# A change to a kernel

A Trainium2 kernel in Tile for eight cores. Each change is traced through the code before it is run; then its result is given, and at the end why.

## The inputs

From the reference program:

~~~python
kernel_name = 'mk_decoder_preln_d1_seqx_r4_574ece'
~~~

The reference program's inputs, by name, type and shape, before any split over the cores:

~~~text
x: bfloat16 [32, 100, 512]
ctx_512: bfloat16 [32, 361, 128]
L0_attn_wq: bfloat16 [512, 16, 128]
L0_attn_wk: bfloat16 [512, 16, 128]
L0_attn_wv: bfloat16 [512, 16, 128]
L0_attn_wo: bfloat16 [16, 128, 512]
L0_attn_q_scale: bfloat16 [128]
L0_attn_k_scale: bfloat16 [128]
L0_xattn_Wq: bfloat16 [512, 512]
L0_xattn_Wkv_expand: bfloat16 [1024, 128]
L0_xattn_Wout: bfloat16 [512, 512]
L0_ffn_Wg: bfloat16 [1408, 512]
L0_ffn_Wu: bfloat16 [1408, 512]
L0_ffn_Wd: bfloat16 [512, 1408]
L0_ffn_Wr: bfloat16 [8, 512]
L0_ffn_Ag: bfloat16 [8, 16, 512]
L0_ffn_Bg: bfloat16 [8, 1408, 16]
L0_ffn_Au: bfloat16 [8, 16, 512]
L0_ffn_Bu: bfloat16 [8, 1408, 16]
L0_ffn_Ad: bfloat16 [8, 16, 1408]
L0_ffn_Bd: bfloat16 [8, 512, 16]
~~~

## The kernel

This version passes the check below.

~~~python
from contextlib import ExitStack
import concourse.bass as bass
import concourse.tile as tile
from concourse import mybir
from concourse.masks import make_identity
BF = mybir.dt.bfloat16
HF = mybir.dt.float16
F32 = mybir.dt.float32
U32 = mybir.dt.uint32
ACT = mybir.ActivationFunctionType
ALU = mybir.AluOpType
AX = mybir.AxisListType
NB = 4
T = 100
TT = NB * T
D = 512
KT = 4
H = 16
DFF = 1408
NI = 11
HT2 = 200
def input_shard_spec():
    return {
        "x": (("core_a", "core_b", "hbm"), None, None),
        "ctx_512": (("core_a", "core_b", "hbm"), None, None),
    }
class Sched:
    GAP = 0.13
    def __init__(self, slots):
        self.t = 0.0
        self.cur = 0.0
        self.eng = {"A": 0.0, "D": 0.0, "P": 0.0}
        self.slots = {k: [0.0] * n for k, n in slots.items()}
        self.held = {}
        self.ev = {}
        self.chains = []
    def add(self, bursts, ready=0.0, dense=False):
        self.chains.append([list(bursts), ready, dense])
    def post(self, e, d):
        st = max(self.eng[e], self.cur + self.GAP)
        self.eng[e] = self.cur = st + d
    def pick(self, da, dd):
        a = max(self.eng["A"], self.cur + self.GAP) + da
        d = max(self.eng["D"], self.cur + self.GAP) + dd
        e = "A" if a < d else "D"
        self.post(e, da if e == "A" else dd)
        return e
    def done(self, name):
        self.ev[name] = self.cur + self.GAP
    def free(self, key):
        tag, i = self.held.pop(key)
        self.slots[tag][i] = self.cur + self.GAP
    def hold(self, tag, key):
        self.held[key] = (tag, self.took[tag])
        del self.took[tag]
    def run(self):
        while self.chains:
            best = None
            for c in self.chains:
                fn, dur, tags, evs = c[0][0]
                at = c[1]
                for e in evs:
                    at = max(at, self.ev.get(e, 1e9))
                for tag in tags:
                    at = max(at, min(self.slots[tag]))
                if at <= self.t:
                    best = (c, self.t)
                    break
                if best is None or at < best[1]:
                    best = (c, at)
            c, at = best
            assert at < 1e8, ("stuck", [x[0][0][3] for x in self.chains])
            fn, dur, tags, evs = c[0].pop(0)
            self.t = at + dur
            self.cur = self.t
            self.took = {}
            for tag in tags:
                i = self.slots[tag].index(min(self.slots[tag]))
                self.slots[tag][i] = 1e9
                self.took[tag] = i
            self.rel = {}
            fn()
            for tag, i in self.took.items():
                self.slots[tag][i] = self.rel.get(tag, self.cur) + self.GAP
            c[1] = self.t if c[2] or self.cur == self.t else self.cur + self.GAP
            if not c[0]:
                self.chains.remove(c)
def win(b):
    return 128 if b < NB - 1 else T
def kernel(tc, ins, outs):
    nc = tc.nc
    ins = {k: v[tuple([slice(None)] * len(v.shape))] for k, v in ins.items()}
    out = outs[0][:, :, :]
    with ExitStack() as es:
        const = es.enter_context(tc.sbuf_pool(name="const", bufs=1))
        wts = es.enter_context(tc.sbuf_pool(name="wts", bufs=1))
        act = es.enter_context(tc.sbuf_pool(name="act", bufs=1))
        wk = es.enter_context(tc.sbuf_pool(name="wk", bufs=2))
        psum = es.enter_context(tc.psum_pool(name="psum", bufs=1))
        p1c = tc.sbuf_pool(name="p1", bufs=1)
        p1 = p1c.__enter__()
        NBUF = {"mm": 2, "rb": 2, "S": 2, "po": 2}
        def ps(tag, shape, dtype=F32):
            return psum.tile(shape, dtype, tag=tag, name="ps_" + tag, bufs=NBUF[tag])
        x_sb = act.tile([128, NB, D], BF, name="x_sb")
        for b in range(NB):
            nc.sync.dma_start(out=x_sb[:T, b, :], in_=ins["x"][b])
        wq, wk_, wv = [], [], []
        def load_qkv(hg, which):
            for lst, n in which:
                t = p1.tile([128, KT, 512], BF, name="w", tag="w" + n, bufs=4)
                src = ins["L0_attn_w" + n].rearrange("(k p) h d -> p k (h d)", p=128)
                nc.sync.dma_start(out=t[:], in_=src[:, :, hg * 512:(hg + 1) * 512])
                lst.append(t)
        load_qkv(0, ((wq, "q"), (wk_, "k"), (wv, "v")))
        qks = const.tile([128, 2], BF, name="qks")
        nc.scalar.dma_start(out=qks[:, 0:1], in_=ins["L0_attn_q_scale"].unsqueeze(1))
        nc.scalar.dma_start(out=qks[:, 1:2], in_=ins["L0_attn_k_scale"].unsqueeze(1))
        for hg in range(1, 4):
            load_qkv(hg, ((wq, "q"), (wk_, "k"), (wv, "v")))
        wo = wts.tile([128, H, D], BF, name="wo")
        for g in range(4):
            nc.sync.dma_start(out=wo[:, g * 4:g * 4 + 4, :],
                              in_=ins["L0_attn_wo"][g * 4:g * 4 + 4].rearrange("h d e -> d h e"))
        ctxT = act.tile([128, NB, 112], BF, name="ctxT")
        for b in range(NB):
            nc.sync.dma_start_transpose(out=ctxT[:, b:b + 1, :], in_=ins["ctx_512"][b, 0:112, :])
        wkvT = wts.tile([128, 1, 1024], BF, name="wkvT")
        nc.sync.dma_start_transpose(out=wkvT[:], in_=ins["L0_xattn_Wkv_expand"])
        wqT = wts.tile([128, KT, 512], BF, name="wqT")
        nc.sync.dma_start_transpose(out=wqT[:], in_=ins["L0_xattn_Wq"])
        woT = wts.tile([128, KT, 512], BF, name="woT")
        nc.sync.dma_start_transpose(out=woT[:], in_=ins["L0_xattn_Wout"])
        wrn = wk.tile([8, 512], BF, name="wrn", tag="wrn", bufs=1)
        nc.sync.dma_start(out=wrn[:], in_=ins["L0_ffn_Wr"])
        wgT = wts.tile([128, KT, DFF], BF, name="wgT")
        nc.sync.dma_start_transpose(out=wgT[:], in_=ins["L0_ffn_Wg"])
        wuT = wts.tile([128, KT, DFF], BF, name="wuT")
        nc.sync.dma_start_transpose(out=wuT[:], in_=ins["L0_ffn_Wu"])
        sqk = const.tile([128, 1], F32, name="sqk")
        nc.vector.tensor_tensor(out=sqk[:], in0=qks[:, 0:1], in1=qks[:, 1:2], op=ALU.mult)
        identb = const.tile([128, 128], BF, name="identb")
        make_identity(nc, identb[:])
        identh = const.tile([128, 128], HF, name="identh")
        nc.vector.tensor_copy(out=identh[:], in_=identb[:])
        ones128 = const.tile([128, 128], BF, name="ones128")
        nc.vector.memset(ones128[:], 1.0)
        maskz = const.tile([128, 4, T], F32, name="maskz")
        nc.gpsimd.memset(maskz[:], 0.0)
        maskb = const.tile([128, 4, T], HF, name="maskb")
        nc.gpsimd.affine_select(out=maskb[:], in_=maskz[:], pattern=[[0, 4], [-1, T]], compare_op=ALU.is_ge,
                                fill=-30000.0, base=0, channel_multiplier=1)
        eps6 = const.tile([128, 1], F32, name="eps6")
        nc.vector.memset(eps6[:], 1e-6)
        iota8 = const.tile([128, 8], F32, name="iota8")
        nc.gpsimd.iota(iota8[:], pattern=[[1, 8]], base=0, channel_multiplier=0, allow_small_or_imprecise_dtypes=True)
        mhalf = const.tile([128, 1], F32, name="mhalf")
        nc.vector.memset(mhalf[:], -0.5)
        nc.scalar.preload_act_table_set("natural_log_exp_and_others")
        es.enter_context(tc.manual_schedule(engines={mybir.EngineType.PE}))
        sc = Sched(NBUF)
        MM2, MM4, MM5, MM1 = 0.1025, 0.205, 0.263, 0.054
        def evac(out_, in_, da, dd):
            if sc.pick(da, dd) == "A":
                nc.scalar.copy(out=out_, in_=in_)
            else:
                nc.vector.tensor_copy(out=out_, in_=in_)
        def ln_apply(src_b):
            st = wk.tile([128, 6], F32, name="st", tag="st", bufs=4)
            nc.vector.bn_stats(out=st[:T], in_=src_b)
            mv = wk.tile([128, 2], F32, name="mv", tag="mv", bufs=4)
            nc.vector.bn_aggr(out=mv[:T], in_=st[:T])
            vv = wk.tile([128, 1], F32, name="vv", tag="vv", bufs=4)
            nc.vector.tensor_scalar(out=vv[:T], in0=mv[:T, 1:2], scalar1=1e-5, scalar2=None, op0=ALU.add)
            rs = wk.tile([128, 1], F32, name="rs", tag="rs", bufs=4)
            nc.gpsimd.tensor_tensor(out=rs[:T], in0=vv[:T], in1=mhalf[:T], op=ALU.pow)
            xn = wk.tile([128, D], HF, name="xn", tag="xn", bufs=3)
            nc.vector.tensor_scalar(out=xn[:T], in0=src_b, scalar1=mv[:T, 0:1], scalar2=rs[:T], op0=ALU.subtract,
                                    op1=ALU.mult)
            for e, d in (("D", 0.6), ("D", 0.3), ("P", 0.5), ("D", 0.55)):
                sc.post(e, d)
            return xn
        def ln_T(xn, dstT, b):
            pt = ps("po", [128, KT, T], HF)
            for k in range(KT):
                nc.tensor.transpose(pt[:, k, :], xn[:T, k * 128:(k + 1) * 128], identh[:T, :T])
            evac(dstT[:, :, b * T:(b + 1) * T], pt[:], 0.384, 0.273)
        xnT = p1.tile([128, KT, TT], HF, name="xnT")
        for b in range(NB):
            def f(b=b, xn=ln_apply(x_sb[:T, b, :])):
                ln_T(xn, xnT, b)
                sc.done(("xn", b))
            sc.add([(f, 0.33, ["po"], [])], 6.0 + 0.8 * b)
        oT = act.tile([128, H, TT], HF, name="oT")
        RW, HT, VS, RQ, SQ = {}, {}, {}, {}, {}
        def c_qk(s):
            h, hg = divmod(s, 4)
            c = slice(h * HT2, h * HT2 + HT2)
            bursts = []
            prev = [("S", s - 2, bb) for bb in range(2)] if s >= 2 else []
            for nm, w in (("q", wq[hg]), ("k", wk_[hg])):
                for jj in range(2):
                    def f(nm=nm, w=w, jj=jj):
                        if jj == 0:
                            RW[nm, s] = p1.tile([128, 4, HT2], HF, name="rw" + nm, tag="rw" + nm, bufs=2)
                            SQ[nm, s] = p1.tile([128, 4, HT2], BF, name="sq" + nm, tag="sq" + nm, bufs=2)
                        rw = RW[nm, s]
                        j2 = slice(2 * jj, 2 * jj + 2)
                        p = ps("mm", [128, 2, HT2])
                        for u in range(2):
                            j = 2 * jj + u
                            for k in range(KT):
                                nc.tensor.matmul(p[:, u, :], lhsT=w[:, k, j * 128:(j + 1) * 128], rhs=xnT[:, k, c],
                                                 start=(k == 0), stop=(k == KT - 1))
                        evac(rw[:, j2, :], p[:], 0.384, 0.48)
                        sc.rel["mm"] = sc.cur
                        nc.vector.tensor_tensor(out=SQ[nm, s][:, j2, :], in0=rw[:, j2, :], in1=rw[:, j2, :], op=ALU.mult)
                        sc.post("D", 0.28)
                        sc.done(("sq" + nm, s, jj))
                    bursts.append((f, 8 * MM2, ["mm"], prev + [("xn", 2 * h), ("xn", 2 * h + 1)] + [("w", hg, nm)]))
            return bursts
        def c_normq(s):
            def f():
                sst = ps("rb", [128, 2, 4])
                for bb in range(2):
                    for j in range(4):
                        w = 128 if bb == 0 else T
                        nc.tensor.matmul(sst[:w, bb, j:j + 1], lhsT=SQ["q", s][:, j, bb * T:bb * T + w],
                                         rhs=ones128[:, 0:1], start=True, stop=True)
                lq = wk.tile([128, 8], F32, name="lq", tag="lq")
                nc.scalar.activation(out=lq[:T], in_=sst[:T].rearrange("p b j -> p (b j)"), func=ACT.Ln, bias=eps6[:T],
                                     scale=1.0 / 128)
                rq = wk.tile([128, 2, 4], F32, name="rq", tag="rq", bufs=3)
                nc.scalar.activation(out=rq[:T].rearrange("p b j -> p (b j)"), in_=lq[:T], func=ACT.Exp, scale=-0.5)
                sc.post("A", 0.1)
                sc.post("A", 0.2)
                RQ[s] = rq
                sc.done(("rq", s))
            return [(f, 0.5, ["rb"], [("sqq", s, 0), ("sqq", s, 1)])]
        def c_normk(s):
            bursts = []
            for jj in range(2):
                def f(jj=jj):
                    if jj == 0:
                        HT[s] = p1.tile([128, 4, HT2], HF, name="htk", tag="htk", bufs=2)
                    j2 = slice(2 * jj, 2 * jj + 2)
                    ss = ps("rb", [128, 2, HT2])
                    nc.tensor.matmul(ss[:].rearrange("p a t -> p (a t)"), lhsT=ones128[:],
                                     rhs=SQ["k", s][:, j2, :].rearrange("p a t -> p (a t)"), start=True, stop=True)
                    ln = p1.tile([128, 2, HT2], F32, name="ln", tag="ln", bufs=1)
                    nc.scalar.activation(out=ln[:], in_=ss[:], func=ACT.Ln, bias=eps6[:], scale=1.0 / 128)
                    sc.post("A", 0.384)
                    sc.rel["rb"] = sc.cur
                    rr = p1.tile([128, 2, HT2], HF, name="rr", tag="rr", bufs=1)
                    nc.scalar.activation(out=rr[:], in_=ln[:], func=ACT.Exp, scale=-0.5)
                    sc.post("A", 0.4)
                    nc.vector.scalar_tensor_tensor(out=HT[s][:, j2, :], in0=RW["k", s][:, j2, :], scalar=sqk[:], in1=rr[:],
                                                   op0=ALU.mult, op1=ALU.mult)
                    sc.post("D", 0.45)
                    sc.done(("ht", s, jj))
                bursts.append([(f, MM4, ["rb"], [("sqk", s, jj)] + ([("S", s - 2, 0), ("S", s - 2, 1)] if s >= 2 else []))])
            return bursts
        def c_v(s):
            h, hg = divmod(s, 4)
            bursts = []
            for bb in range(2):
                def f(bb=bb):
                    if bb == 0:
                        VS[s] = p1.tile([128, 2, 512], HF, name="v", tag="v", bufs=2)
                    b = 2 * h + bb
                    p = ps("mm", [128, 512])
                    for k in range(KT):
                        nc.tensor.matmul(p[:win(b)], lhsT=xnT[:, k, b * T:b * T + win(b)], rhs=wv[hg][:, k, :],
                                         start=(k == 0), stop=(k == KT - 1))
                    evac(VS[s][:T, bb, :], p[:T], 0.478, 0.6)
                    sc.done(("v", s, bb))
                bursts.append((f, 4 * MM5, ["mm"], [("w", hg, "v"), ("xn", min(2 * h + bb + 1, 3))]
                               + ([("o", s - 2, 0), ("o", s - 2, 1)] if s >= 2 else [])))
            return bursts
        def c_attn(s, bb):
            h, hg = divmod(s, 4)
            b = 2 * h + bb
            w = 128 if bb == 0 else T
            o = bb * T
            X = {}
            def f1():
                q, k, rq = RW["q", s], HT[s], RQ[s]
                S = ps("S", [128, 4, T])
                for j in range(4):
                    nc.tensor.matmul(S[:w, j, :], lhsT=q[:, j, o:o + w], rhs=k[:, j, o:o + T], start=True, stop=True)
                sc.done(("S", s, bb))
                nm_ = wk.tile([128, 4], F32, name="nmx", tag="nmx", bufs=4)
                nc.vector.tensor_reduce(out=nm_[:T], in_=S[:T], axis=AX.X, op=ALU.max, negate=True)
                nb_ = wk.tile([128, 4], F32, name="nbx", tag="nbx", bufs=4)
                nc.vector.tensor_tensor(out=nb_[:T], in0=nm_[:T], in1=rq[:T, bb, :], op=ALU.mult)
                den = wk.tile([128, 4], F32, name="den", tag="den", bufs=4)
                P = wk.tile([128, 4, T], HF, name="P", tag="P", bufs=4)
                for j in range(4):
                    nc.scalar.activation(out=P[:T, j, :], in_=S[:T, j, :], func=ACT.Exp, bias=nb_[:T, j:j + 1],
                                         scale=rq[:T, bb, j:j + 1], accum_out=den[:T, j:j + 1])
                sc.post("D", 0.48)
                sc.post("D", 0.07)
                sc.post("A", 1.3)
                sc.rel["S"] = sc.cur
                rden = wk.tile([128, 4], F32, name="rden", tag="rden", bufs=4)
                nc.vector.reciprocal(out=rden[:T], in_=den[:T])
                sc.post("D", 0.1)
                X["Pn"] = Pn = wk.tile([128, 4, T], HF, name="Pn", tag="Pn", bufs=4)
                nc.gpsimd.tensor_tensor(out=Pn[:T], in0=P[:T], in1=rden[:T].unsqueeze(2).to_broadcast([T, 4, T]),
                                        op=ALU.mult)
                sc.post("P", 1.0)
            def f2():
                pt = ps("po", [128, 4, T], HF)
                for j in range(4):
                    nc.tensor.transpose(pt[:T, j, :], X["Pn"][:T, j, :], identh[:T, :T])
                X["PT"] = wk.tile([128, 4, T], HF, name="PT", tag="PT", bufs=4)
                evac(X["PT"][:T], pt[:T], 0.384, 0.3)
            def f3():
                O = ps("po", [128, 4, T])
                for j in range(4):
                    nc.tensor.matmul(O[:, j, :], lhsT=VS[s][:T, bb, j * 128:(j + 1) * 128], rhs=X["PT"][:T, j, :],
                                     start=True, stop=True)
                evac(oT[:, hg * 4:hg * 4 + 4, b * T:(b + 1) * T], O[:], 0.384, 0.48)
                sc.done(("o", s, bb))
            return [(f1, 4 * MM1, ["S"], [("ht", s, 0), ("ht", s, 1), ("rq", s)]), (f2, 4 * MM1, ["po"], []),
                    (f3, 4 * MM1, ["po"], [("v", s, bb)])]
        k2z = act.tile([128, 4, NB, 4, T], HF, name="k2z")
        nc.gpsimd.memset(k2z[:], 0.0)
        sc.eng["P"] = 13.0
        wrT = wts.tile([128, KT, 8], BF, name="wrT")
        v2 = act.tile([128, NB, H, 33], HF, name="v2")
        nc.vector.memset(v2[:, :, :, 32:33], 1.0)
        def c_kv2():
            bursts = []
            def fr():
                pt = ps("po", [128, KT, 8], BF)
                for k in range(KT):
                    nc.tensor.transpose(pt[:, k, :], wrn[:, k * 128:(k + 1) * 128], identb[:8, :8])
                evac(wrT[:], pt[:], 0.1, 0.1)
            bursts.append((fr, 0.1, ["po"], []))
            for m in range(4):
                def f(m=m):
                    p = ps("mm", [128, NB, T])
                    nc.tensor.matmul(p[:], lhsT=wkvT[:, 0, m * 128:(m + 1) * 128], rhs=ctxT[:, :, 0:T], start=True,
                                     stop=True)
                    for j in range(4):
                        evac(k2z[32 * j:32 * j + 32, m, :, j, :], p[32 * j:32 * j + 32], 0.384, 0.48)
                    sc.done(("k2", m))
                bursts.append((f, MM4, ["mm"], []))
            for b in range(NB):
                def f(b=b):
                    p = ps("mm", [128, 512])
                    nc.tensor.matmul(p[:112], lhsT=ctxT[:, b, :], rhs=wkvT[:, 0, 512:1024], start=True, stop=True)
                    evac(v2[:T, b, :, 0:32], p[:T].rearrange("p (h d) -> p h d", h=H), 0.478, 0.6)
                    sc.done(("v2", b))
                bursts.append((f, MM5, ["mm"], []))
            return bursts
        x1 = act.tile([128, NB, D], F32, name="x1")
        xn2T = act.tile([128, KT, TT], HF, name="xn2T")
        xn3T = act.tile([128, KT, TT], HF, name="xn3T")
        q2 = act.tile([128, 4, TT], HF, name="q2")
        masks = act.tile([128, 4, NB, 8], BF, name="masks")
        maskT = act.tile([128, 4, TT], BF, name="maskT")
        last_exp = [None]
        AT2 = {}
        def c_wo(b):
            X = {}
            bursts = []
            bb = b % 2
            for g in range(4):
                def f(g=g):
                    if g == 0:
                        X["p"] = ps("mm", [128, D])
                        sc.hold("mm", ("wo", b))
                    p = X["p"]
                    for h in range(4 * g, 4 * g + 4):
                        nc.tensor.matmul(p[:T], lhsT=oT[:, h, b * T:(b + 1) * T], rhs=wo[:, h, :], start=(h == 0),
                                         stop=(h == H - 1))
                    if g == 3:
                        nc.vector.tensor_tensor(out=x1[:T, b, :], in0=p[:T], in1=x_sb[:T, b, :], op=ALU.add)
                        sc.post("D", 0.6)
                        sc.free(("wo", b))
                        X["xn"] = ln_apply(x1[:T, b, :])
                ev = [("o", 4 * (b // 2) + 3, bb)] if g == 3 else [("o", 4 * (b // 2) + (3 if b < 2 else 2), bb)]
                bursts.append((f, 4 * MM5, ["mm"] if g == 0 else [], ev + ([("v", 7, 1)] if b >= 2 else [])))
            def ft():
                ln_T(X["xn"], xn2T, b)
            def fq():
                p = ps("mm", [128, 4, T])
                for m in range(4):
                    for k in range(KT):
                        nc.tensor.matmul(p[:, m, :], lhsT=wqT[:, k, m * 128:(m + 1) * 128],
                                         rhs=xn2T[:, k, b * T:(b + 1) * T], start=(k == 0), stop=(k == KT - 1))
                nc.scalar.mul(out=q2[:, :, b * T:(b + 1) * T], in_=p[:], mul=float(32.0 ** -0.5))
                sc.post("A", 0.384)
                sc.done(("q2", b))
            return bursts + [(ft, 4 * MM1, ["po"], []), (fq, 16 * MM1, ["mm"], [])]
        def c_xattn(b, m):
            X = {}
            def f1():
                S = ps("S", [128, 4, T])
                Sf = S[:T].rearrange("p a t -> p (a t)")
                nc.tensor.matmul(Sf, lhsT=q2[:, m, b * T:(b + 1) * T],
                                 rhs=k2z[:, m, b, :, :].rearrange("p a t -> p (a t)"), start=True, stop=False)
                nc.tensor.matmul(Sf, lhsT=identh[:, 0:T], rhs=maskb[:].rearrange("p a t -> p (a t)"), start=False,
                                 stop=True)
                nm_ = wk.tile([128, 4], F32, name="nmx", tag="nmx", bufs=4)
                nc.vector.tensor_reduce(out=nm_[:T], in_=S[:T], axis=AX.X, op=ALU.max, negate=True)
                X["P"] = P = wk.tile([128, 4, T], HF, name="P", tag="P", bufs=4)
                for j in range(4):
                    nc.scalar.activation(out=P[:T, j, :], in_=S[:T, j, :], func=ACT.Exp, bias=nm_[:T, j:j + 1])
                sc.post("D", 0.48)
                sc.post("A", 0.92)
            def f2():
                pt = ps("po", [128, 4, T], HF)
                for j in range(4):
                    nc.tensor.transpose(pt[:T, j, :], X["P"][:T, j, :], identh[:T, :T])
                X["PT"] = wk.tile([128, 4, T], HF, name="PT", tag="PT", bufs=4)
                evac(X["PT"][:T], pt[:T], 0.384, 0.3)
            def f3():
                if b not in AT2:
                    AT2[b] = wk.tile([128, H, 32], HF, name="at2", tag="at2")
                O2 = ps("rb", [128, 4, 33])
                for j in range(4):
                    nc.tensor.matmul(O2[:T, j, :], lhsT=X["PT"][:T, j, :], rhs=v2[:T, b, m * 4 + j, :], start=True, stop=True)
                rden = wk.tile([128, 4, 1], F32, name="rden2", tag="rden2", bufs=4)
                nc.vector.reciprocal(out=rden[:T], in_=O2[:T, :, 32:33])
                nc.vector.tensor_tensor(out=AT2[b][:T, 4 * m:4 * m + 4, :], in0=O2[:T, :, 0:32],
                                        in1=rden[:T].to_broadcast([T, 4, 32]), op=ALU.mult)
                sc.post("D", 0.13)
                sc.post("D", 0.22)
                sc.done(("at2", b, m))
            return [(f1, 2 * MM4, ["S"], [("q2", b), ("k2", m)]), (f2, 4 * MM1, ["po"], []),
                    (f3, 0.2, ["rb"], [("v2", b)])]
        def c_xout(b):
            X = {}
            def f1():
                pt = ps("po", [128, KT, T], HF)
                at2f = AT2[b][:].rearrange("p h d -> p (h d)")
                for k in range(KT):
                    nc.tensor.transpose(pt[:, k, :], at2f[:T, k * 128:(k + 1) * 128], identh[:T, :T])
                X["at2T"] = wk.tile([128, KT, T], HF, name="at2T", tag="at2T")
                evac(X["at2T"][:], pt[:], 0.384, 0.273)
            def f2():
                p = ps("mm", [128, D])
                for k in range(KT):
                    nc.tensor.matmul(p[:T], lhsT=X["at2T"][:, k, :], rhs=woT[:, k, :], start=(k == 0), stop=(k == KT - 1))
                nc.vector.tensor_tensor(out=x1[:T, b, :], in0=p[:T], in1=x1[:T, b, :], op=ALU.add)
                sc.post("D", 0.6)
                sc.rel["mm"] = sc.cur
                X["xn"] = ln_apply(x1[:T, b, :])
            def f3():
                ln_T(X["xn"], xn3T, b)
                sc.done(("xn3", b))
            def f4():
                p = ps("mm", [128, 8])
                for k in range(KT):
                    nc.tensor.matmul(p[:T], lhsT=xn3T[:, k, b * T:b * T + T], rhs=wrT[:, k, :], start=(k == 0),
                                     stop=(k == KT - 1))
                X["me"] = router_tail(b, p)
            def f5():
                mp = ps("mm", [128, 4, T])
                for kd in range(4):
                    nc.tensor.matmul(mp[:, kd, :], lhsT=X["me"][:T, kd * 8:(kd + 1) * 8, :].rearrange("p e r -> p (e r)"),
                                     rhs=identb[:T, :T], start=True, stop=True)
                evac(maskT[:, :, b * T:(b + 1) * T], mp[:], 0.384, 0.48)
                sc.done(("mask", b))
            return [(f1, 4 * MM1, ["po"], [("at2", b, m) for m in range(4)]), (f2, 4 * MM5, ["mm"], []),
                    (f3, 4 * MM1, ["po"], []), (f4, 0.2, ["mm"], []), (f5, 4 * MM1, ["mm"], [])]
        def router_tail(b, p):
            mx = wk.tile([128, 1], F32, name="rmx", tag="rmx")
            nc.vector.tensor_reduce(out=mx[:T], in_=p[:T], axis=AX.X, op=ALU.max, negate=True)
            pr = wk.tile([128, 8], F32, name="pr", tag="pr")
            sm = wk.tile([128, 1], F32, name="sm", tag="sm")
            last_exp[0] = nc.scalar.activation(out=pr[:T], in_=p[:T], func=ACT.Exp, bias=mx[:T], accum_out=sm[:T])
            rsm = wk.tile([128, 1], F32, name="rsm", tag="rsm")
            nc.vector.reciprocal(out=rsm[:T], in_=sm[:T])
            nc.vector.tensor_scalar(out=pr[:T], in0=pr[:T], scalar1=rsm[:T], scalar2=None, op0=ALU.mult)
            m8 = wk.tile([128, 8], F32, name="m8", tag="m8")
            nc.vector.max(out=m8[:T], in_=pr[:T])
            ix = wk.tile([128, 8], U32, name="ix", tag="ix")
            nc.vector.max_index(out=ix[:T], in_max=m8[:T], in_values=pr[:T])
            ixf = wk.tile([128, 2], F32, name="ixf", tag="ixf")
            nc.vector.tensor_copy(out=ixf[:T], in_=ix[:T, 0:2])
            m1 = wk.tile([128, 8], F32, name="m1", tag="m1")
            nc.vector.tensor_scalar(out=masks[:T, 0, b, :], in0=iota8[:T], scalar1=ixf[:T, 0:1], scalar2=2.0,
                                    op0=ALU.is_equal, op1=ALU.mult)
            nc.vector.tensor_scalar(out=m1[:T], in0=iota8[:T], scalar1=ixf[:T, 1:2], scalar2=2.0, op0=ALU.is_equal,
                                    op1=ALU.mult)
            nc.vector.tensor_tensor(out=masks[:T, 1, b, :], in0=m1[:T], in1=masks[:T, 0, b, :], op=ALU.subtract)
            nc.vector.tensor_scalar(out=masks[:T, 2, b, :], in0=masks[:T, 0, b, :], scalar1=m8[:T, 0:1], scalar2=None,
                                    op0=ALU.mult)
            nc.vector.tensor_scalar(out=masks[:T, 3, b, :], in0=m1[:T], scalar1=m8[:T, 1:2], scalar2=None, op0=ALU.mult)
            me = wk.tile([128, 32, 16], BF, name="me", tag="me")
            nc.vector.tensor_copy(out=me[:T].rearrange("p (k e) r -> p k e r", k=4),
                                  in_=masks[:T, :, b, :].unsqueeze(3).to_broadcast([T, 4, 8, 16]))
            for e, d in (("D", 0.13), ("A", 0.25), ("D", 1.0)):
                sc.post(e, d)
            sc.rel["mm"] = sc.cur
            sc.done(("rexp", b))
            sc.post("D", 1.0)
            return me
        for i, (hg, nm) in enumerate((hg, nm) for hg in range(4) for nm in "qkv"):
            sc.ev["w", hg, nm] = 7.0 + 1.6 * i
        for s in range(8):
            sc.add(c_normq(s))
            for cb in c_normk(s):
                sc.add(cb)
            for bb in range(2):
                sc.add(c_attn(s, bb))
        for b in range(NB):
            sc.add(c_wo(b))
            for m in range(4):
                sc.add(c_xattn(b, m))
            sc.add(c_xout(b))
        dense = []
        for s in range(8):
            dense += c_qk(s) + c_v(s)
        sc.add(dense, dense=True)
        sc.add(c_kv2(), 40.0, dense=True)
        sc.run()
        p1c.__exit__(None, None, None)
        late = es.enter_context(tc.sbuf_pool(name="late", bufs=1, reuse_waits="tile"))
        aT = {}
        for n in "gu":
            aT[n] = late.tile([128, KT, 128], BF, name="aT" + n)
            nc.sync.dma_start_transpose(out=aT[n][:], in_=ins["L0_ffn_A" + n].rearrange("e r d -> (e r) d"))
        bT = {}
        for n in "gu":
            natb = late.tile([128, NI, 8, 16], BF, name="natb", tag="natb", bufs=2)
            for e in range(8):
                nc.sync.dma_start(out=natb[:, :, e, :], in_=ins["L0_ffn_B" + n][e].rearrange("(i p) r -> p i r", p=128))
            bT[n] = late.tile([128, NI, 128], BF, name="bT" + n)
            nc.sync.dma_start_transpose(out=bT[n][:], in_=natb[:].rearrange("p i e r -> p (i e r)"))
        adT = late.tile([128, NI, 128], BF, name="adT")
        nc.sync.dma_start_transpose(out=adT[:], in_=ins["L0_ffn_Ad"].rearrange("e r f -> (e r) f"))
        wdT = late.tile([128, NI, D], BF, name="wdT")
        nc.sync.dma_start_transpose(out=wdT[:], in_=ins["L0_ffn_Wd"])
        natbd = late.tile([128, 4, 8, 16], BF, name="natbd", tag="natbd", bufs=1)
        for i in range(4):
            nc.sync.dma_start(out=natbd[:, i], in_=ins["L0_ffn_Bd"][:, i * 128:(i + 1) * 128, :].rearrange("e p r -> p e r"))
        bdT = late.tile([128, 4, 128], BF, name="bdT")
        nc.sync.dma_start_transpose(out=bdT[:], in_=natbd[:].rearrange("p i e r -> p (i e r)"))
        tm = late.tile([128, 2, 2, TT], BF, name="tm")
        hb = late.tile([128, NI, TT], BF, name="hb")
        mine = late.tile([128, NB, D], BF, name="mine")
        first_silu = [None]
        def ffn_half(h):
            c = slice(h * HT2, h * HT2 + HT2)
            X = {"GU": {}, "HV": {}}
            def ft():
                tp = ps("mm", [128, 2, HT2])
                for s in range(2):
                    for k in range(KT):
                        nc.tensor.matmul(tp[:, s, :], lhsT=aT["gu"[s]][:, k, :], rhs=xn3T[:, k, c], start=(k == 0),
                                         stop=(k == KT - 1))
                for v in range(2):
                    nc.vector.tensor_tensor(out=tm[:, :, v, c], in0=tp[:],
                                            in1=maskT[:, v, c].unsqueeze(1).to_broadcast([128, 2, HT2]), op=ALU.mult)
                    sc.post("D", 0.48)
                sc.done(("tm", h))
                X["dacc"] = ps("po", [128, 2, HT2])
            ready = [("xn3", b) for b in (2 * h, 2 * h + 1)] + [("rexp", b) for b in range(NB)]
            sc.add([(ft, 8 * MM2, ["mm"], ready + [("mask", 2 * h), ("mask", 2 * h + 1)])])
            def glu(i, dst):
                GU = X["GU"][i]
                sg = wk.tile([128, HT2], BF, name="sg", tag="sg", bufs=4)
                si = nc.scalar.activation(out=sg[:], in_=GU[:, 0, :], func=ACT.Silu)
                if first_silu[0] is None:
                    first_silu[0] = si
                    tc.add_manual_dep(si.ins, last_exp[0].ins.name,
                                      mybir.DependencyInfo(mybir.DependencyClass.NoSync, mybir.DependencyReason.DATA),
                                      reason="activation table order")
                nc.vector.tensor_tensor(out=dst, in0=sg[:], in1=GU[:, 1, :], op=ALU.mult)
                sc.post("A", 0.22)
                sc.post("D", 0.28)
            def lora(i, v):
                for s, bt in ((0, bT["g"]), (1, bT["u"])):
                    nc.tensor.matmul(X["GU"][i][:, s, :], lhsT=bt[:, i, :], rhs=tm[:, s, v - 1, c], start=False,
                                     stop=True, skip_group_check=True)
                X["HV"][i, v] = wk.tile([128, HT2], BF, name="hv", tag="hv", bufs=8)
                glu(i, X["HV"][i, v][:])
            def down(i, v):
                nc.tensor.matmul(X["dacc"][:, v - 1, :], lhsT=adT[:, i, :], rhs=X["HV"][i, v][:],
                                 start=(i == 0 and v == 1), stop=(i == NI - 1), skip_group_check=True)
            def c_tile(i):
                tag = "S" if i % 2 else "rb"
                def f1():
                    X["GU"][i] = GU = ps(tag, [128, 2, HT2])
                    sc.hold(tag, ("GU", h, i))
                    for s, wT in ((0, wgT), (1, wuT)):
                        for k in range(KT):
                            nc.tensor.matmul(GU[:, s, :], lhsT=wT[:, k, i * 128:(i + 1) * 128], rhs=xn3T[:, k, c],
                                             start=(k == 0 and s == 0), stop=(k == KT - 1), skip_group_check=True)
                    glu(i, hb[:, i, c])
                    sc.done(("hb", h, i))
                def f2():
                    lora(i, 1)
                def f3():
                    lora(i, 2)
                    sc.free(("GU", h, i))
                def f4():
                    down(i, 1)
                    down(i, 2)
                    sc.done(("down", h, i))
                return [(f1, 8 * MM2, [tag], ready), (f2, 2 * MM2, [], [("tm", h)]), (f3, 2 * MM2, [], []),
                        (f4, 2 * MM2, [], [("down", h, i - 1)] if i else [])]
            for i in range(NI):
                sc.add(c_tile(i))
            def fd():
                X["dm"] = wk.tile([128, 2, HT2], BF, name="dm", tag="dm")
                nc.vector.tensor_tensor(out=X["dm"][:], in0=X["dacc"][:], in1=maskT[:, 2:4, c], op=ALU.mult)
                sc.post("D", 0.48)
                sc.done(("dm", h))
            sc.add([(fd, 0.0, [], [("down", h, NI - 1)])])
            def c_out(b):
                Y = {}
                bursts = []
                for g, (i0, i1) in enumerate(((0, 4), (4, 8), (8, NI))):
                    def f(i0=i0, i1=i1):
                        if i0 == 0:
                            Y["p"] = ps("mm", [128, D])
                            sc.hold("mm", ("wd", b))
                        for i in range(i0, i1):
                            nc.tensor.matmul(Y["p"][:T], lhsT=hb[:, i, b * T:(b + 1) * T], rhs=wdT[:, i, :],
                                             start=(i == 0), stop=False)
                    bursts.append((f, (i1 - i0) * MM5, ["mm"] if g == 0 else [], [("hb", h, i1 - 1), ("tm", 1 if h else 0)]))
                def f():
                    o = (b % 2) * T
                    for v in range(2):
                        nc.tensor.matmul(Y["p"][:T], lhsT=X["dm"][:, v, o:o + T], rhs=bdT[:].rearrange("p a b -> p (a b)"),
                                         start=False, stop=(v == 1))
                    nc.vector.tensor_tensor(out=mine[:T, b, :], in0=Y["p"][:T], in1=x1[:T, b, :], op=ALU.add)
                    sc.post("D", 0.6)
                    sc.free(("wd", b))
                return bursts + [(f, 2 * MM5, [], [("dm", h)])]
            for b in (2 * h, 2 * h + 1):
                sc.add(c_out(b))
        print("MODEL attention end", sc.t, sc.eng)
        ffn_half(0)
        ffn_half(1)
        sc.run()
        print("MODEL end", sc.t, sc.eng)
        for b in range(NB):
            every = late.tile([128, 8, D], BF, name="every", tag="every", bufs=2)
            with tc.collective(replica_groups=[list(range(8))], shared_outs=[every[:T]], sems=1) as cc:
                (recv,) = cc.sems
                inc = cc.remote_dma_broadcast_einops(every[:T], mine[:T, b, :], remote_sem=recv, repeat="R p f -> S p R f")
                cc.wait_inc(recv, inc, acquire=[every[:T]])
            nc.sync.dma_start(out=out.rearrange("(r b) t d -> t r b d", r=8)[:, :, b, :], in_=every[:T])
~~~

## The check

Each version is built for the chip and then run in the instruction-level simulator with its race detector on. The run must end, and the outputs must be finite and agree with the reference within bounds. A version can fail by a data race, a semaphore race, a deadlock, NaN or inf, wrong values, a read of memory that it has not written, or a refusal by the build. The simulator fills memory that was never written with NaN and refuses most reads of bytes that still belong to an earlier tile. Tile gives a tile its slot at its first write; tiles of one tag take their slots in the order in which the code first writes them, while other ready work may be reordered; a deadlock over slots is found when the kernel is built.

## Change 1, to the kernel above

~~~diff
--- before.py
+++ after.py
@@ -29,20 +29,31 @@
     def __init__(self, slots):
         self.t = 0.0
         self.cur = 0.0
-        self.eng = {"A": 0.0, "D": 0.0, "P": 0.0}
+        self.eng = {"A": [], "D": [], "P": []}
+        self.busy = {"A": 0.0, "D": 0.0, "P": 0.0}
         self.slots = {k: [0.0] * n for k, n in slots.items()}
         self.held = {}
         self.ev = {}
         self.chains = []
+        self.idle = []
+        self.last = 0.0
     def add(self, bursts, ready=0.0, dense=False):
         self.chains.append([list(bursts), ready, dense])
+    def place(self, e, d):
+        at = self.cur + self.GAP
+        n = 0
+        for n, (a, b) in enumerate(self.eng[e]):
+            if at + d <= a:
+                return at, n
+            at = max(at, b)
+        return at, len(self.eng[e])
     def post(self, e, d):
-        st = max(self.eng[e], self.cur + self.GAP)
-        self.eng[e] = self.cur = st + d
+        at, n = self.place(e, d)
+        self.eng[e].insert(n, (at, at + d))
+        self.busy[e] += d
+        self.cur = at + d
     def pick(self, da, dd):
-        a = max(self.eng["A"], self.cur + self.GAP) + da
-        d = max(self.eng["D"], self.cur + self.GAP) + dd
-        e = "A" if a < d else "D"
+        e = "A" if self.place("A", da)[0] + da < self.place("D", dd)[0] + dd else "D"
         self.post(e, da if e == "A" else dd)
         return e
     def done(self, name):
@@ -72,6 +83,8 @@
             assert at < 1e8, ("stuck", [x[0][0][3] for x in self.chains])
             fn, dur, tags, evs = c[0].pop(0)
             self.t = at + dur
+            for e in self.eng:
+                self.eng[e] = [x for x in self.eng[e] if x[1] > self.t]
             self.cur = self.t
             self.took = {}
             for tag in tags:
@@ -79,6 +92,9 @@
                 self.slots[tag][i] = 1e9
                 self.took[tag] = i
             self.rel = {}
+            if at > self.last + 0.2:
+                self.idle.append((round(self.last, 2), round(at - self.last, 2), tags, evs, getattr(fn, "__qualname__", "")[40:]))
+            self.last = self.t
             fn()
             for tag, i in self.took.items():
                 self.slots[tag][i] = self.rel.get(tag, self.cur) + self.GAP
@@ -145,6 +161,13 @@
         nc.vector.tensor_copy(out=identh[:], in_=identb[:])
         ones128 = const.tile([128, 128], BF, name="ones128")
         nc.vector.memset(ones128[:], 1.0)
+        csel = const.tile([128, 4, 128], BF, name="csel")
+        nc.vector.memset(csel[:], 0.0)
+        rsel = const.tile([128, 4, 128], HF, name="rsel")
+        nc.vector.memset(rsel[:], 0.0)
+        for j in range(4):
+            nc.vector.memset(csel[:, j, 32 * j:32 * j + 32], 1.0)
+            nc.vector.memset(rsel[32 * j:32 * j + 1, j, :], 1.0)
         maskz = const.tile([128, 4, T], F32, name="maskz")
         nc.gpsimd.memset(maskz[:], 0.0)
         maskb = const.tile([128, 4, T], HF, name="maskb")
@@ -238,27 +261,35 @@
                 sc.done(("rq", s))
             return [(f, 0.5, ["rb"], [("sqq", s, 0), ("sqq", s, 1)])]
         def c_normk(s):
-            bursts = []
+            X = {}
+            prev = [("S", s - 2, 0), ("S", s - 2, 1)] if s >= 2 else []
+            def f0():
+                ss = ps("rb", [128, HT2])
+                for j in range(4):
+                    nc.tensor.matmul(ss[:], lhsT=csel[:, j, :], rhs=SQ["k", s][:, j, :], start=(j == 0), stop=(j == 3))
+                ln = p1.tile([128, HT2], F32, name="ln", tag="ln", bufs=1)
+                nc.scalar.activation(out=ln[:], in_=ss[:], func=ACT.Ln, bias=eps6[:], scale=1.0 / 128)
+                sc.post("A", 0.29)
+                sc.rel["rb"] = sc.cur
+                X["rr"] = p1.tile([128, HT2], HF, name="rr", tag="rr", bufs=2)
+                nc.scalar.activation(out=X["rr"][:], in_=ln[:], func=ACT.Exp, scale=-0.5)
+                sc.post("A", 0.27)
+            bursts = [(f0, 4 * MM2, ["rb"], [("sqk", s, 0), ("sqk", s, 1)])]
             for jj in range(2):
                 def f(jj=jj):
                     if jj == 0:
                         HT[s] = p1.tile([128, 4, HT2], HF, name="htk", tag="htk", bufs=2)
                     j2 = slice(2 * jj, 2 * jj + 2)
-                    ss = ps("rb", [128, 2, HT2])
-                    nc.tensor.matmul(ss[:].rearrange("p a t -> p (a t)"), lhsT=ones128[:],
-                                     rhs=SQ["k", s][:, j2, :].rearrange("p a t -> p (a t)"), start=True, stop=True)
-                    ln = p1.tile([128, 2, HT2], F32, name="ln", tag="ln", bufs=1)
-                    nc.scalar.activation(out=ln[:], in_=ss[:], func=ACT.Ln, bias=eps6[:], scale=1.0 / 128)
-                    sc.post("A", 0.384)
-                    sc.rel["rb"] = sc.cur
-                    rr = p1.tile([128, 2, HT2], HF, name="rr", tag="rr", bufs=1)
-                    nc.scalar.activation(out=rr[:], in_=ln[:], func=ACT.Exp, scale=-0.5)
-                    sc.post("A", 0.4)
-                    nc.vector.scalar_tensor_tensor(out=HT[s][:, j2, :], in0=RW["k", s][:, j2, :], scalar=sqk[:], in1=rr[:],
+                    R = ps("rb", [128, 2, HT2])
+                    for u in range(2):
+                        nc.tensor.matmul(R[:, u, :], lhsT=rsel[:, 2 * jj + u, :], rhs=X["rr"][:], start=True, stop=True)
+                    nc.vector.scalar_tensor_tensor(out=HT[s][:, j2, :], in0=RW["k", s][:, j2, :], scalar=sqk[:], in1=R[:],
                                                    op0=ALU.mult, op1=ALU.mult)
-                    sc.post("D", 0.45)
+                    sc.post("D", 0.5)
                     sc.done(("ht", s, jj))
-                bursts.append([(f, MM4, ["rb"], [("sqk", s, jj)] + ([("S", s - 2, 0), ("S", s - 2, 1)] if s >= 2 else []))])
+                    if jj == 0:
+                        sc.cur = sc.t
+                bursts.append((f, 2 * MM2, ["rb"], prev))
             return bursts
         def c_v(s):
             h, hg = divmod(s, 4)
@@ -326,7 +357,7 @@
                     (f3, 4 * MM1, ["po"], [("v", s, bb)])]
         k2z = act.tile([128, 4, NB, 4, T], HF, name="k2z")
         nc.gpsimd.memset(k2z[:], 0.0)
-        sc.eng["P"] = 13.0
+        sc.eng["P"] = [(7.0, 13.0)]
         wrT = wts.tile([128, KT, 8], BF, name="wrT")
         v2 = act.tile([128, NB, H, 33], HF, name="v2")
         nc.vector.memset(v2[:, :, :, 32:33], 1.0)
@@ -504,8 +535,7 @@
             sc.ev["w", hg, nm] = 7.0 + 1.6 * i
         for s in range(8):
             sc.add(c_normq(s))
-            for cb in c_normk(s):
-                sc.add(cb)
+            sc.add(c_normk(s))
             for bb in range(2):
                 sc.add(c_attn(s, bb))
         for b in range(NB):
@@ -636,11 +666,11 @@
                 return bursts + [(f, 2 * MM5, [], [("dm", h)])]
             for b in (2 * h, 2 * h + 1):
                 sc.add(c_out(b))
-        print("MODEL attention end", sc.t, sc.eng)
+        print("MODEL attention end", sc.t, sc.busy)
         ffn_half(0)
         ffn_half(1)
         sc.run()
-        print("MODEL end", sc.t, sc.eng)
+        print("MODEL end", sc.t, sc.busy)
         for b in range(NB):
             every = late.tile([128, 8, D], BF, name="every", tag="every", bufs=2)
             with tc.collective(replica_groups=[list(range(8))], shared_outs=[every[:T]], sems=1) as cc:
~~~

### Trace

1. Hunks in order.
- `Sched.__init__`, `place`, `post`, `pick`: engine occupancy becomes lists of busy intervals. This alters emission order and the `evac` engine choice.
- `run`: drops past intervals and records `idle`.
- `const`: new `csel` [128,4,128] BF and `rsel` [128,4,128] HF, filled by memsets.
- `c_normk`: becomes one chain `f0, f(0), f(1)`. Tiles are `ss` [128,200] and `R` [128,2,200] in tag `rb`, `ln` [128,200] F32 x1 and `rr` [128,200] HF x2.
- `sc.eng["P"] = [(7.0, 13.0)]`; one `sc.add(c_normk(s))`; the prints use `sc.busy`.

2. Scheduler code. With an empty list `place` returns `(cur+GAP, 0)`. With [(7,13)], cur 6.0 and d 0.5, at is 6.13; 6.63 <= 7 returns index 0, so the list stays sorted. With d 1.0, 7.13 > 7, so at becomes 13 and the index returned is `len` = 1. The pruning `x[1] > self.t` keeps order. Does any line still use `eng` as a number? `post`, `pick`, the `sc.eng["P"]` assignment and both prints were the users, and all are converted. `getattr(fn, "__qualname__", "")` is harmless, and `last` is set in `__init__`.

3. Arithmetic of `f0`. `csel[:, j, 32 * j:32 * j + 32] = 1`, so matmul j adds sum over p of `SQ["k", s][p, j, t]` to output rows 32j..32j+31 and zero to the other rows. For j=0, `start=True` clears the bank's bits and writes all 128 rows x 200 columns; j=1..3 accumulate. Rows 0-31 end with head 0's sum and rows 96-127 with head 3's. All 128 rows of `ss` are therefore written, and `Ln` with `scale=1.0 / 128` and `eps6` sees a value above 0. `ln` and `rr` are fully written.

4. Arithmetic of `f(jj)`. `rsel[32 * j:32 * j + 1, j, :] = 1` selects row 32j: R[m,u,t] = rr[32(2jj+u), t]. For jj=0, u=1 that is row 32, head 1; for jj=1, u=1 it is row 96, head 3. The other rows contribute 0 times a finite number. Multiplying an fp16 value by 1.0 and summing with zeros in fp32 loses nothing, so R equals the old `rr`, which was fp16 as well. The product `RW * sqk * R` is unchanged in meaning.

5. Operand legality. The memset starts at partitions 0, 32, 64 and 96, each a quadrant start. Both `rsel` and `rr` are HF; both `csel` and `SQ` are BF. The `scalar_tensor_tensor` has one tensor input in PSUM (`R`), with `RW` and `sqk` in SBUF; the Trainium skill's PSUM page allows at most one tensor input from PSUM on VectorE. `R` takes 2*200*4 = 1600 B, within a 2048 B bank.

6. Does the second `start=True` in R's bank destroy the first half? It clears bits, not data, and u=0 is already complete with no further accumulation. Columns 0-199 remain. Within `ss` there is only one group. This closes.

7. Ordering of the new memsets. `csel` is zeroed and then partly rewritten on the same tile, and matmuls read it later. These are tracked accesses to pool tiles, so the dependencies and semaphores are generated. The diff writes no manual wait.

8. Can `rr` with 2 slots deadlock? Exp(s+2) needs the slot of `rr` s, freed by the R matmuls of s. `f0(s+2)` needs `("sqk", s+2, ...)`, set by `c_qk(s+2)`, whose `prev` needs `("S", s, 0)` and `("S", s, 1)`. Those come from `c_attn(s)`, which needs `("ht", s, 0)` and `("ht", s, 1)`, set by `f(0)` and `f(1)` of s. For s=0 and s+2=2, R(0) is thus always ahead of ss(2) in PE order. The same holds for s=5 and 7. At most two `rr` are live.

9. The other slots. `htk` has 2: `f` carries `prev` = S(s-2), so its readers are ahead on PE. `SQ` and `RW` have 2: `c_qk(s)` waits for S(s-2), and `f0(s-2)` and STT(s-2) precede that. `ln` has 1: its only reader is the following Exp, which waits at most for an `rr` slot whose freeing matmuls are already earlier on PE.

10. `if jj == 0: sc.cur = sc.t` makes the model free the `rb` slot at t+0.13, though the VectorE read of R ends later. Does that reuse the bank early? No: the slot is released by Tile from the actual readers, and the model number only orders PE. A later `rb` user stalls on the STT, which needs only earlier PE work (step 8), `RW`, and an `htk` slot already freed by S(s-2). No cycle. `done("ht", s, 0)` comes before the reset, so its time is right.

11. Could the altered order leave the model "stuck", or starve held tags? `c_wo` for b>=2 takes `mm` only after `("v", 7, 1)`, when the dense chain is finished; o(7) then needs only rb, S and po. The first `sc.run()` drains all masks before `ffn_half`. Within the FFN the half-0 tiles stand earlier in the chain list with the same slot needs, so half-1 tiles cannot hold `S` or `rb` ahead of them. `at2` has 2 slots: b=2 needs `wo(2)` after o(7,0), while b=0 was ready after o(3,0) and has priority. That is likely but not certain, as `c_kv2` starts at 40.0 at the end of the list.

12. Space, in bytes per partition padded to 32.
- `const`: 3328 + 1024 + 1024 = 5376.
- `wts`: 16384 + 2048 + 4096 + 4096 + 11264 + 11264 + 64 = 49216.
- `act`: 4096 + 896 + 12800 + 12800 + 4224 + 8192 + 4*3200 + 256 = 56064.
- `wk`: `wrn` 1024, `xn` 3072, `P`/`Pn`/`PT` 9600, `at2` 2048, `at2T` 1600, `me` 2048, `sg` 1664, `hv` 3328, `dm` 1600, small tiles 1824: 27808.
- `p1`: weights 49152, `xnT` 3200, rw/sq 12800, `htk` 3200, `ln` 800, `rr` 832, `v` 4096: 74080 (74848 before).

The total is 212544, against 211264 before. The Trainium skill's SBUF page gives about 208 KiB usable, which leaves a few hundred bytes. `late` is about 62 KB and replaces `p1`, so it fits. Any hidden constants of the builder are not printed, so the margin stays thin but positive.

13. Weighing: the arithmetic, bank use and slot order all close. The riskiest new access is R's bank being read by VectorE while PE moves on, closed by Tile's tracked `rb` release together with `prev` and `("sqk", ...)`. What remains is the thin space margin, a build refusal if anything unseen takes more, and after that an order-dependent slot deadlock from the new model. A pass is the forecast.

Verdict before the run: it passes the check (chance of passing: 77 in 100).

### Result

The version deadlocked.

~~~text
concourse.bass_interp.DeadlockException: Deadlock detected!
Tile PT_1797 (needed by I-1798, InstTensorCopy from kernel.py::188) is waiting for a slot of tag 'PT' (without tag= or offset=, a tile's tag is its name) of pool 'wk' (bufs=4); all of that tag's slots are held by PT_1643, PT_1674, PT_1758, PT_1790.
Tile ps_po_1844 (needed by I-1845, InstMatmult from kernel.py::209) is waiting for a slot of tag 'po' of pool 'psum' (bufs=2); all of that tag's slots are held by ps_po_1792, ps_po_1824.
If the tiles on a line above must be live at the same time, raise bufs= for their tag or give some of them another tag.
Core 0, ins I-1830, InstTensorCopy from kernel.py::188 deadlocked waiting for instruction I-1798, InstTensorCopy from kernel.py::188 to start in instruction I-1830
Core 0, ins I-1846, InstMatmult from kernel.py::209 deadlocked waiting for instruction I-1845, InstMatmult from kernel.py::209 to start in instruction I-1846
Core 0, ins I-1847, InstMatmult from kernel.py::209 deadlocked waiting for instruction I-1846, InstMatmult from kernel.py::209 to start in instruction I-1847
Core 0, ins I-1849, InstTensorCopy from kernel.py::188 deadlocked waiting for instruction I-1846, InstMatmult from kernel.py::209 to complete in instruction I-1849
Core 0, ins I-1849, InstTensorCopy from kernel.py::188 deadlocked waiting for instruction I-1848, InstMatmult from kernel.py::209 to complete in instruction I-1849
Core 0, ins I-1849, InstTensorCopy from kernel.py::188 deadlocked waiting for instruction I-1845, InstMatmult 
~~~

## Trying a fix

ScalarE's copy I-1798 would empty ps_po_1792 into PT_1797, but four PT slots are held; I-1830 queues behind it, likely holding ps_po_1824. PE stops at I-1845, the `ln_T` transpose into ps_po_1844, so every `f3` that would free a PT lies later in PE order. `Sched` models S, po, rb and mm, not PT. In `c_attn` at most two PTs await `("v", s, bb)`, since `dense` puts `c_v(s)` before `c_qk(s + 1)`. So `c_xattn` supplies the rest, likely stalled on `("v2", b)`: `c_kv2` is last in the chain list, runs k2 before v2, and the new `place` changed the order. One repair is to start no `c_xattn` before its v2. Gating only `f2` would pile up P; holding a modelled PT could block attention while `c_wo` holds mm.

~~~diff
--- before.py
+++ after.py
@@ -462,5 +462,5 @@
                 sc.post("D", 0.22)
                 sc.done(("at2", b, m))
-            return [(f1, 2 * MM4, ["S"], [("q2", b), ("k2", m)]), (f2, 4 * MM1, ["po"], []),
+            return [(f1, 2 * MM4, ["S"], [("q2", b), ("k2", m), ("v2", b)]), (f2, 4 * MM1, ["po"], []),
                     (f3, 0.2, ["rb"], [("v2", b)])]
         def c_xout(b):
~~~

In the model, a `c_xattn` chain that has begun now waits only for po and rb, which drain without v2, so PTs should not gather. A waiting chain holds nothing, and `c_kv2` needs no cross-attention result, so the model cannot become stuck by this edge. Space is unchanged. The new order still leaves `at2` with 2 slots and PT with 4 unmodelled, and a later fault in the feed-forward part may have been hidden. A pass is more likely than not. Chance of passing: 73 in 100.

The patched version passed the check.

The run confirms that the edge clears the deadlock; it was not run on a chip. It does not show that v2 was the wait. "So `c_xattn` supplies the rest" goes too far: `c_attn`'s `f3` also waits for `["po"]`. The patch orders more than needed, giving up the overlap of `f1` and `f2` with v2. `Sched(NBUF)` still omits `PT`, `P`, `Pn` and `at2`; counting them is the place to mend.

## Why change 1 failed

The rule comes from the code: `tc.manual_schedule(engines={mybir.EngineType.PE})` fixes the order on TensorE, so that order must fit every finite tag. `tag="PT", bufs=4` is written in `f2` and released only after `f3`'s matmuls, and no count in `Sched` ties the two. Before the change, only its particular modelled times and bursts gave an order that fitted. A fifth open `f2` is not fatal by itself, since PE can go on to an `f3` while other slots are free. Here both `po` slots were held as well, and I-1845 stood ahead of every `f3` that would free a `PT`.

On a chip. The build stops while the instructions are being ordered, so no program exists and nothing reaches a chip.

The trace in hindsight. Steps 8, 9 and 11 asked about slots of `rr`, `htk`, `SQ`, `RW`, `ln` and `at2`, but never `PT`; step 12 counted "`P`/`Pn`/`PT` 9600" only as bytes. It was assumed that `PT`, a tag untouched by the diff, stays safe, although step 1 recorded that the emission order changes. `sc = Sched(NBUF)` beside `tag="PT", bufs=4`, with `f2` and `f3` as separate bursts, showed the gap. Confirming the overflow before the run means running the greedy loop with the printed durations.

Step 10 closed with "No cycle" by following only the normalisation's needs.

Step 11 said that "o(7) then needs only rb, S and po"; it needs slots of `P`, `Pn` and `PT` too. The claim of step 13 that "slot order" closes is false for the same reason. Step 11 left `at2` as "likely but not certain", and step 13 ranked an order-dependent slot deadlock second, behind space. The class was named, the tag was not. The patched version uses the same space and passed, so the thin space margin was no fault. Its order is still one that the model does not hold to the slots of `PT` or `at2`.

To carry over. When a change alters the order or the timing model of a hand-fixed TensorE schedule, list every finite tag, SBUF ones included, whose tiles are written after one burst and released by a later one, and check that the scheduler counts it or that dependencies bound its open tiles, as they do for `htk`. A tag with neither is protected only by the old order.
